# A change to a kernel

A Trainium2 kernel in raw Bass. Each change is traced through the code before it is run; then its result is given, and at the end why.

## The inputs

From the reference program:

~~~python
kernel_name = 'mk_vit_tower_cls_d2_tok_img1024_r4_761f64'
~~~

The reference program's inputs, by name, type and shape:

~~~text
x: float32 [16, 3, 96, 96]
cls_tok: float32 [1, 1, 256]
L0_tok_Wp: float32 [768, 256]
L0_tok_bp: float32 [256]
L0_tok_ln1_g: float32 [768]
L0_tok_ln1_b: float32 [768]
L0_tok_ln2_g: float32 [256]
L0_tok_ln2_b: float32 [256]
L0_attn_Wq: float32 [256, 256]
L0_attn_bq: float32 [256]
L0_attn_Wk: float32 [256, 256]
L0_attn_bk: float32 [256]
L0_attn_Wv: float32 [256, 256]
L0_attn_bv: float32 [256]
L0_attn_Wo: float32 [256, 256]
L0_attn_bo: float32 [256]
L0_ffn_centroids: float32 [8, 256]
L0_ffn_ln_g: float32 [8, 256]
L0_ffn_ln_b: float32 [8, 256]
L0_ffn_w1: float32 [8, 1024, 256]
L0_ffn_b1: float32 [8, 1024]
L0_ffn_w2: float32 [8, 256, 1024]
L0_ffn_b2: float32 [8, 256]
L1_attn_w_q: float32 [256, 256]
L1_attn_w_k: float32 [256, 256]
L1_attn_w_v: float32 [256, 256]
L1_attn_w_o: float32 [256, 256]
L1_ffn_router_w: float32 [256, 8]
L1_ffn_router_b: float32 [8]
L1_ffn_w1: float32 [8, 256, 2048]
L1_ffn_w2: float32 [8, 1024, 256]
~~~

## The kernel

This version passes the check below. Parts that the changes do not touch are left out, as marked.

~~~python
from contextlib import ExitStack
import numpy as np
import concourse.bass as bass
from concourse import mybir
P = 128
IMAGES, CHANNELS, SIDE, PATCH = 16, 3, 96, 16
GRID = SIDE // PATCH
SEQ = GRID * GRID + 1
TOKENS = IMAGES * SEQ
TILES = -(-TOKENS // P)
ROWS = TILES * P
D = 256
DC = D // P
PD = PATCH * PATCH * CHANNELS
PC = PD // P
HEADS, HD = 16, 16
PAIRS = IMAGES // 2
PW = 2 * SEQ
# ... lines 19 to 33 left out
SCALE = HD ** -0.5
# ... lines 35 to 43 left out
def constant_columns():
    p = np.arange(P)[:, None]
    token = np.arange(ROWS).reshape(TILES, P).T
    inv_freq = 1.0 / 10000.0 ** (np.arange(0, HD, 2, dtype=np.float32) / HD)
    angle = np.outer(np.arange(SEQ, dtype=np.float32), inv_freq.astype(np.float32))
    freq = (np.arange(P) % HD) // 2
    sign = np.where(np.arange(P) % 2 == 0, -1.0, 1.0)[:, None]
    q = np.arange(P) % QPAD
    causal = np.where(np.arange(SEQ)[None, :] > q[:, None], NEG, 0.0)
    valid = (token < TOKENS)
    image = np.where(valid, token // SEQ, -1)
    is_patch = valid & (token % SEQ != 0)
    flat = np.arange(ROWS)
    own_block = np.append(np.arange(EXPERTS - 1), LAST_BLOCK)
    tables = {
        "ident": np.eye(P),
        "minus_half": np.full((P, TILES), -0.5),
        "cos": np.cos(angle).T[freq],
# ... lines 62 to 67 stand in the diff
        "pad_slot": np.where(valid, 0, DUMP + token - TOKENS),
        "earlier": np.triu(np.ones((P, P)), 1),
        "ones": np.ones((P, P)),
        "first": (valid[:, :, None] * (EXPERTS - np.arange(EXPERTS))).reshape(P, -1),
        "full": np.broadcast_to(WIN * np.arange(1, 1 + SPILLS), (P, SPILLS)),
        "own_window": np.broadcast_to(WIN * own_block - 1, (P, EXPERTS)),
        "to_spill": np.broadcast_to(WIN * (STATIC - own_block), (P, EXPERTS)),
        "last_slot": WIN * LAST_BLOCK + p,
        "upto": np.broadcast_to(np.tril(np.ones((EXPERTS, EXPERTS))).reshape(-1), (P, EXPERTS * EXPERTS)),
# ... lines 77 to 84 stand in the diff
    for name, table in tables.items():
        where[name] = (at, at + table.shape[1])
        at += table.shape[1]
    join = lambda ts: np.concatenate([np.asarray(t, np.float32) for t in ts.values()], 1)
    return join(tables), join(row_tables), where
CONST, CONST_ROWS, CONST_AT = constant_columns()
CONST_FIRST = P + TILES
def vit_tower(nc, xp, cls_ln2b, Wp, ln1, bp, ln2_g, const, const_rows, wa0, ba0, wo0, bo0, cent, w1_0, w2_0, par_0, b2_0,
              wa1, router, router_b, w1_1, w2_1, out):
    with ExitStack() as ctx:
        def sb(name, shape, dt=F32):
            return ctx.enter_context(nc.sbuf_tensor(name, shape, dt))
        def sem(name):
            return ctx.enter_context(nc.semaphore(name))
        slots_in = nc.dram_tensor("slots_in", [SLOTS, D], F32)
        slots_out = nc.dram_tensor("slots_out", [SLOTS, D], F32)
        slot_row = nc.dram_tensor("slot_row", [P, TILES], F32)
        cst = sb("cst", [P, CONST.shape[1]])
        def table(name, rows=P):
# ... lines 104 to 110 stand in the diff
        earlier_b = sb("earlier_b", [P, P], BF16)
        ones_b = sb("ones_b", [P, P], BF16)
        arena = sb("arena", [P, RING0 * SLOT0])
        late = arena[:, EARLY0 * SLOT0:]
        patches = late[:, 0:TILES * PD].rearrange("p (t d) -> p t d", d=PD)
        wide = late[:, TILES * PD:TILES * PD + IMAGES * D]
        rest = late[:, TILES * PD + IMAGES * D:]
        patchT = wide[:, 0:PC * ROWS].rearrange("p (c n) -> p c n", n=ROWS)
        vD = wide[0:PW].rearrange("p (i d) -> p i d", d=D)
        wp_s = sb("wp_s", [P, PC, D])
# ... lines 121 to 138 left out
        vT = xd_z[:].rearrange("p a t d -> p (a t d)")[:, 0:DC * IMAGES * 2 * SEQ].rearrange(
            "p (c i o k) -> p c i o k", c=DC, i=IMAGES, o=2)
        xT = sb("xT", [P, DC, ROWS])
        oT = sb("oT", [P, DC, ROWS])
        xqb = sb("xqb", [P, TILES, D], BF16)
        xTb = sb("xTb", [P, DC, ROWS], BF16)
# ... lines 145 to 162 left out
        invT = sb("invT", [P, ROWS])
        wsum = sb("wsum", [P, 4])
        wmean = sb("wmean", [P, 4])
        wscale = sb("wscale", [P, 4])
        qk_scale = sb("qk_scale", [P, 1])
        qr, kr = (patches[:].rearrange("p t d -> p (t d)")[:, i * DC * ROWS:(i + 1) * DC * ROWS].rearrange("p (c n) -> p c n", n=ROWS)
                  for i in range(2))
        qW = sb("qW", [P, 2, DC, 2, QPAD])
        pT = rest[0:PW, 0:2 * 8 * P].rearrange("p (b g n) -> p b g n", b=2, g=8)
        vM = rest[0:PW, 2 * 8 * P:2 * 8 * P + 4 * D].rearrange("p (b j d) -> p b j d", b=2, j=2)
        kM = rest[:, 2 * 8 * P + 4 * D:2 * 8 * P + 4 * D + 16 * DC * SEQ].rearrange("p (b c j a k) -> p b c j a k", b=2, c=DC, j=2, a=4)
        sc = sb("sc", [P, 2, 2, 8 * SEQ])
# ... lines 175 to 181 stand in the diff
        gate = sb("gate", [P, TILES])
        r1 = sb("r1", [P, TILES, EXPERTS + 1])
        rsmall = sb("rsmall", [P, TILES])
        hot = sb("hot", [P, TILES + 1, EXPERTS], BF16)
        rank = sb("rank", [P, TILES, EXPERTS])
        cmp = sb("cmp", [P, 2 * TILES * IMAGES])
        nwin = sb("nwin", [P, EXPERTS])
        wend = sb("wend", [P, EXPERTS])
        wbeg = sb("wbeg", [P, EXPERTS])
        winexp = sb("winexp", [P, SPILLS + 3])
# ... lines 192 to 210 left out
        slot_of_token = sc[:].rearrange("p b r n -> p (b r n)")[:, 0:ROWS]
        psum = ctx.enter_context(nc.psum_tensor("psum", [P, 8, 512], F32))
        block = None
        S = {}
        def s(name):
            if name not in S:
                S[name] = sem(name)
            return S[name]
# ... lines 219 to 240 left out
        def loads(sp):
# ... lines 242 to 248 left out
            for dst, src in ((bp_s, bp), (ln2g_s, ln2_g)):
                sp.dma_start(dst[:], src.rearrange("(a d) -> a d", a=1).to_broadcast([P, D])).then_inc(s("in_rows"), 16)
            sp.dma_start(cls_s[:], cls_ln2b[:]).then_inc(s("in_rows"), 16)
            sp.dma_start(cst[:, CONST_FIRST:], const[:, CONST_FIRST:]).then_inc(s("in_const"), 16)
            sp.dma_start(cst_rows[:], const_rows[:]).then_inc(s("in_const"), 16)
# ... lines 254 to 289 left out
        def rows_vector(layer):
            kind, dst = (1, xd) if layer == 0 else (0, x)
            for i in range(ON_SCALAR, TILES):
                nc.vector.tensor_scalar(dst[:, i, :], h[:, i, :], mv[:, i, 0:1], rstd_both[:, kind, i:i + 1],
                                        ALU.subtract, ALU.mult).then_inc(s("rows_normed"), 1)
        def rows_scalar(act, layer):
            kind, dst = (1, xd) if layer == 0 else (0, x)
            act.wait_ge(s("shift_ready"), 1 + 2 * layer)
            for i in range(ON_SCALAR):
                nc.scalar.activation(dst[:, i, :], h[:, i, :], ACT.Identity, bias=shift_both[:, kind, i:i + 1],
# ... lines 300 to 306 left out
        def embed_vector(dve, do):
            nc.vector.memset(zero[:], 0.0).then_inc(s("zeros"), 1)
            do(nc.vector.memset(oT[:], 0.0))
# ... lines 310 to 328 left out
            for stage, i in EMBED_STAGES:
# ... lines 330 to 348 left out
                elif stage == "h":
# ... lines 350 to 352 left out
                    do(nc.vector.tensor_tensor(rstd_of("y", i), rstd_of("y", i), table("is_patch")[:, i:i + 1], ALU.mult))
# ... lines 354 to 370 left out
        def embed_gpsimd(pool):
            pool.wait_ge(s("in_first"), 16)
            for n, (kind, i) in enumerate(EMBED_POWERS):
                k = POWERS_OF[kind]
                pool.wait_ge(s("veps_ready"), n + 1)
                nc.gpsimd.tensor_tensor(rstd3[:, k, i:i + 1], veps3[:, k, i:i + 1], table("minus_half")[:, 0:1],
                                        ALU.pow).then_inc(s("rstd_ready"), 1)
        def two_banks(c):
            b = 2 * (c % 2)
            return psum[:, b:b + 2, :].rearrange("p b n -> p (b n)")[:, 0:ROWS]
# ... lines 381 to 385 left out
        def embed_scalar(act, do):
            act.wait_ge(s("in_embed"), 32)
            for c in range(PC):
                nc.scalar.activation(wpg_s[:, c, :], wp_s[:, c, :], ACT.Copy, scale=ln1_s[:, 0, c:c + 1]).then_inc(s("wpg_ready"), 1)
            for i in range(TILES):
                act.wait_ge(s("patchT_ps"), i + 1)
                nc.scalar.activation(patchT[:, :, i * P:(i + 1) * P], patch_banks(i).rearrange("p (c n) -> p c n", n=P),
                                     ACT.Copy).then_inc(s("patchT"), 1)
                if i == 0:
                    act.wait_ge(s("in_first"), 16)
                    nc.scalar.activation(identb[:], ident, ACT.Copy)
            act.wait_ge(s("in_const"), 32)
            nc.scalar.activation(earlier_b[:], table("earlier"), ACT.Copy)
            nc.scalar.activation(ones_b[:], table("ones"), ACT.Copy)
            nc.scalar.activation(causal_b[:], table("causal"), ACT.Copy).then_inc(s("identb_ready"), 1)
# ... lines 401 to 403 left out
        def turn_embedded_tensor(pe, i):
            pe.wait_ge(s("x_normed"), i + 1)
            for c in range(DC):
                last = nc.tensor.transpose(bank(turned_bank(i))[:, c * P:(c + 1) * P], x[:, i, c * P:(c + 1) * P], ident)
            last.then_inc(s("turned_ps"), 1)
        def turn_embedded_scalar(act, i):
            act.wait_ge(s("turned_ps"), i + 1)
            nc.scalar.activation(xT[:, :, i * P:(i + 1) * P], bank(turned_bank(i))[:, 0:DC * P].rearrange("p (c n) -> p c n", n=P),
                                 ACT.Copy).then_inc(s("turned"), 1)
        def embed_tensor(pe):
# ... lines 414 to 430 left out
            def row_constants(i):
                if i >= 2:
                    pe.wait_ge(s("h_made"), i - 1)
                nc.tensor.matmul(psum[:, 6 + i % 2, 0:D], patch_row[:, i * P:(i + 1) * P], cls_s[:],
# ... lines 435 to 469 left out
        def turn_scalar(act, dst, turned):
            for i in range(TILES):
                act.wait_ge(s("turned_ps"), turned * TILES + i + 1)
                nc.scalar.activation(dst[:, :, i * P:(i + 1) * P], psum[:, i, 0:DC * P].rearrange("p (c n) -> p c n", n=P),
                                     ACT.Copy).then_inc(s("turned"), 1)
        swapped = patches[:].rearrange("p t d -> p (t d)")[:, 2 * DC * ROWS:2 * DC * ROWS + 4 * HALF].rearrange("p (s n) -> p s n", n=HALF)
        def bank(b, parts=P):
            return psum[0:parts, b, :]
        def keep_warm(pe, b, count):
            for _ in range(count):
                nc.tensor.matmul(bank(b)[:, 0:8 * SEQ], identb[:], causal_b[:], start=True, stop=True)
        def attention(layer):
            done = layer * PAIRS
            read = layer * (PAIRS + 2) + 2
# ... lines 484 to 491 left out
            by_key = [("t", p) for p in range(PAIRS)]
# ... lines 493 to 504 left out
            def project_tensor(pe, first=0, end=len(units)):
                for n in range(first, end):
# ... lines 507 to 521 left out
                    if unit[0] == "t":
                        p = unit[1]
                        pe.wait_ge(s("v_read" + L), DC * (p // (PAIRS // 2) + 1))
                        for j in range(2):
                            for c in range(DC):
                                last = nc.tensor.transpose(
                                    unit_psum(n, PW)[:, j * D + c * P:j * D + (c + 1) * P],
# ... lines 529 to 535 left out
            def values_twice(c, half):
                return vT[:, c, half * IMAGES // 2:(half + 1) * IMAGES // 2, :, :]
            def twice(tokens):
                return tokens.rearrange("p (i o k) -> p i o k", o=1, k=SEQ).to_broadcast([P, IMAGES // 2, 2, SEQ])
# ... lines 540 to 550 left out
            def rotate_vector(dve, half):
                images = lambda a: a.rearrange("p (i k) -> p i k", k=SEQ)
                over_images = lambda name: table(name).rearrange("p (o k) -> p o k", o=1).to_broadcast([P, IMAGES // 2, SEQ])
# ... lines 554 to 578 left out
            def project_scalar(act):
                for n, unit in enumerate(units):
# ... lines 581 to 590 left out
                        act.wait_ge(s("unit" + L), n + 1)
                        nc.scalar.activation(rotated_part(turns.index(unit)), unit_psum(n)[:, 0:HALF], ACT.Identity,
                                             bias=ba0_s[:, g, c:c + 1]).then_inc(s("qk_read" + L), 1)
                    if unit[0] == "t":
                        p = unit[1]
                        act.wait_ge(s("unit" + L), n + 1)
                        nc.scalar.activation(vD[:, 2 * p:2 * p + 2, :], unit_psum(n, PW).rearrange("p (j d) -> p j d", d=D),
                                             ACT.Copy).then_inc(s("t_read" + L), 1)
            def scores_psum(buf):
                return psum[:, 2 * buf:2 * buf + 2, 0:8 * SEQ]
            def scores_tensor(pe, p, buf):
# ... lines 602 to 608 stand in the diff
                        rows = slice(64 * j, 64 * j + QPAD)
                        for r in range(2):
                            if layer == 0:
                                block = slice(64 * r, 64 * r + QPAD)
                                nc.tensor.matmul(bank(2 * buf + r)[rows, columns], identb[block, block], causal_b[block, columns],
                                                 start=True, stop=False)
                            last = nc.tensor.matmul(bank(2 * buf + r)[rows, columns], qW[64 * r:64 * r + 64, buf, c, j, :],
                                                    kM[64 * r:64 * r + 64, buf, c, j, :, :].rearrange("p a k -> p (a k)"),
                                                    start=(layer == 1), stop=True)
                last.then_inc(s("sc_ps"), 1)
            def early(p):
                return isinstance(p, int) and p < 2
            def turn_probs_tensor(pe, p, buf):
                pe.wait_ge(s("exp"), done + p + 1)
                if not (isinstance(p, int) and p == 0):
                    pe.wait_ge(s("pT_ready"), done + p)
                for g in range(8):
                    last = nc.tensor.transpose(bank(4 + g // 4, PW)[:, (g % 4) * P:(g % 4 + 1) * P],
                                               prob[:, buf, 2 * g:2 * g + 2, :].rearrange("p a k -> p (a k)"), ident)
                last.then_inc(s("pT_ps"), 1)
            def output_tensor(pe, p, buf):
                pe.wait_ge(s("pT_ready"), done + p + 1)
                pe.wait_ge(s("vM_ready"), done + p + 1)
                dst = bank(6 + buf)
                for g in range(8):
                    r, c, hp = g // 4, (g // 2) % 2, g % 2
                    row = 64 * r + 32 * hp
                    for j in range(2):
# ... lines 637 to 646 stand in the diff
                    project_tensor(pe, 0, LATE + 2)
                    pe.wait_ge(s("t_read" + L), PAIRS)
                    scores_tensor(pe, 0, 0)
                    project_tensor(pe, LATE + 2)
                    scores_tensor(pe, 1, 1)
                else:
                    project_tensor(pe)
                for kind in ("qk", "t", "v"):
                    pe.wait_ge(s(f"{kind}_read" + L), read_count(len(units), kind))
                if layer == 1:
                    keep_warm(pe, 6, 8)
                    scores_tensor(pe, 0, 0)
# ... lines 659 to 669 stand in the diff
                    if i == TILES - 1:
                        pe.wait_ge(s("pT_ready"), done + PAIRS)
                    for c in range(DC):
                        if layer == 0:
                            last = nc.tensor.matmul(tile_bank(i), oT[:, c, i * P:(i + 1) * P], wo0_s[:, c, :], start=(c == 0), stop=(c == DC - 1))
                        else:
                            last = nc.tensor.transpose(tile_bank(i)[:, c * P:(c + 1) * P], oT[:, c, i * P:(i + 1) * P], ident)
# ... lines 677 to 685 stand in the diff
                finish(3)
                keep_warm(pe, 5, 4)
                finish(4)
            def softmax_vector(dve, p, buf):
                heads = lambda a: a.rearrange("p r (n k) -> p r n k", k=SEQ)
                dve.wait_ge(s("sc_ps"), done + p + 1)
                nc.vector.reduce_max(smax[:, buf], heads(scores_psum(buf)), AX.X).then_inc(s("smax"), 1)
                dve.wait_ge(s("smax"), done + p + 1)
                if not early(p):
                    dve.wait_ge(s("exp"), done + p - 1)
# ... lines 696 to 714 stand in the diff
                    residual_bias_vector(dve, do)
                else:
# ... lines 717 to 731 stand in the diff
                if not early(p):
                    pool.wait_ge(s("sc_ps"), done + p - 1)
                pair = lambda a: a[:, :, bass.ds(p * PW, PW)].rearrange("p c (j k) -> p c j k", k=SEQ)
                nc.gpsimd.tensor_copy(qW[:, buf, :, :, 0:SEQ], pair(qr))
                for c in range(DC):
                    last = nc.gpsimd.tensor_tensor(
                        kM[:, buf, c, :, :, :],
                        kr[:, c, bass.ds(p * PW, PW)].rearrange("p (j o k) -> p j o k", o=1, k=SEQ).to_broadcast([P, 2, 4, SEQ]),
                        table("head4").rearrange("p (o a u) -> p o a u", o=1, u=1).to_broadcast([P, 2, 4, SEQ]), ALU.mult)
                last.then_inc(s("kM_ready"), 1)
            def gpsimd(pool):
# ... lines 743 to 747 left out
                if layer == 0:
                    add_gpsimd(pool, 1)
                pool.wait_ge(s("rotated") if layer == 0 else s("qk_read" + L), len(turns))
                with pool.Fori(2, PAIRS // 2) as u:
                    for b in range(2):
                        spread_gpsimd(pool, u * 2 + b, b)
            def mask_values_scalar(act, p, buf):
                act.wait_ge(s("o_read"), read + p - 1)
                of_heads = lambda a, odd: a.rearrange("p j (n a d) -> p (j n) a d", a=2, d=HD)[:, :, odd, :]
                for odd in range(2):
# ... lines 758 to 763 stand in the diff
                    if not early(p):
                        act.wait_ge(s("pT_ps"), done + p - 1)
                    nc.scalar.activation(prob[:, buf].rearrange("p n k -> p (n k)"), sc[:, buf].rearrange("p r n -> p (r n)"), ACT.Exp,
                                         scale=SCALE if layer == 0 else qk_scale[:, 0:1]).then_inc(s("exp"), 1)
                    if not (isinstance(p, int) and p == 0):
# ... lines 769 to 777 stand in the diff
                act.wait_ge(s("t_read" + L), PAIRS)
                step(0, 0)
                step(1, 1)
                with act.Fori(1, PAIRS // 2 - 1) as u:
                    for b in range(2):
# ... lines 783 to 788 stand in the diff
        def moe(layer):
            L = f"_m{layer}"
            F1 = FF * (1 + layer)
            w1, w2 = (w1_0, w2_0) if layer == 0 else (w1_1, w2_1)
            logit_w = cent_s if layer == 0 else router_s
            HC = F1 // P
            SLOT, EARLY, RING = (SLOT0, EARLY0, RING0) if layer == 0 else (SLOT1, EARLY1, RING1)
            LOOPED, EXTRA, LAST = STATIC % RING, EXPERTS % RING, (EXPERTS - 1) % RING
            def w1_slot(slot):
                return arena[:, slot * SLOT:slot * SLOT + DC * F1]
            def w2_slot(slot):
# ... lines 800 to 808 left out
            def tail_windows(engine, body):
                engine.wait_ge(s("table"), 1 + layer)
                count, pairs = load_count(engine), load_pairs(engine)
                with engine.Fori(0, pairs) as u:
# ... lines 813 to 816 left out
            def logits_tensor(pe):
                def logits(i):
                    pe.wait_ge(s("turned"), (1 + layer) * TILES + i + 1)
                    for c in range(DC):
                        last = nc.tensor.matmul(bank(7)[:, i * EXPERTS:(i + 1) * EXPERTS], xT[:, c, i * P:(i + 1) * P],
# ... lines 822 to 829 left out
                keep_warm(pe, 6, 8)
                pe.wait_ge(s("hot"), 1 + layer)
                ranks = bank(5)[:, 0:(TILES + 1) * EXPERTS]
# ... lines 833 to 837 left out
                keep_warm(pe, 4, 4)
            def route_vector(dve, do):
# ... lines 840 to 845 left out
                logits = bank(7)[:, 0:TILES * EXPERTS].rearrange("p (t e) -> p t e", e=EXPERTS)
# ... lines 847 to 857 left out
                do(nc.vector.tensor_tensor(mark, mark, table("first").rearrange("p (t e) -> p t e", e=EXPERTS), ALU.mult))
# ... lines 859 to 869 left out
                ranks = bank(5)[:, 0:TILES * EXPERTS].rearrange("p (t e) -> p t e", e=EXPERTS)
                do(nc.vector.scalar_tensor_tensor(out=rank[:], in0=ranks, scalar=1.0, in1=picked, op0=ALU.add, op1=ALU.mult))
                for b in range(2):
                    for i in range(TILES):
                        nc.vector.tensor_scalar(chosen[:, i, b * WIN:(b + 1) * WIN], table("slot"), rank[:, i, b:b + 1], None,
                                                ALU.is_equal).then_inc(s("chosen"), 1)
                counts = bank(5)[:, TILES * EXPERTS:(TILES + 1) * EXPERTS]
                c5 = cmp[:, 0:EXPERTS * SPILLS].rearrange("p (e t) -> p e t", t=SPILLS)
                placed = do.post(nc.vector.tensor_tensor(mark, rank[:], per_expert(table("own_window")), ALU.add))
                do(nc.vector.tensor_tensor(c5, counts.rearrange("p (e o) -> p e o", o=1).to_broadcast([P, EXPERTS, SPILLS]),
                                           table("full").rearrange("p (o t) -> p o t", o=1).to_broadcast([P, EXPERTS, SPILLS]), ALU.is_gt))
                do(nc.vector.reduce_sum(nwin[:], c5, AX.X))
                c8 = cmp[:, EXPERTS * SPILLS:EXPERTS * (SPILLS + EXPERTS)].rearrange("p (e f) -> p e f", f=EXPERTS)
                do(nc.vector.tensor_tensor(c8, table("upto").rearrange("p (e f) -> p e f", f=EXPERTS),
# ... lines 884 to 886 left out
                do(nc.vector.scalar_tensor_tensor(out=wbeg[:], in0=wbeg[:], scalar=float(WIN), in1=table("to_spill"), op0=ALU.mult, op1=ALU.add))
# ... lines 888 to 893 left out
                do(nc.vector.tensor_tensor(slot_f[:], slot_f[:], table("pad_slot"), ALU.add))
                nc.vector.tensor_copy(slot_i[:], slot_f[:]).then_inc(s("slots"), 1)
            def tables_vector(dve, do):
                cw = cmp[:, 0:(SPILLS + 2) * EXPERTS].rearrange("p (w e) -> p w e", e=EXPERTS)
                do(nc.vector.tensor_tensor(cw, wend[:].rearrange("p (o e) -> p o e", o=1).to_broadcast([P, SPILLS + 2, EXPERTS]),
                                           table("window").rearrange("p (w o) -> p w o", o=1).to_broadcast([P, SPILLS + 2, EXPERTS]), ALU.is_le))
# ... lines 900 to 912 left out
                dve.sem_inc(s("table"), 1)
# ... lines 914 to 919 left out
                do(nc.vector.reciprocal(gate[:], gate[:]))
# ... lines 921 to 932 left out
            def dispatch_gpsimd(pool):
# ... lines 934 to 937 left out
                for i in range(TILES):
                    pool.indirect_dma_start(out=slots_in[:, :], out_offset=bass.IndirectOffsetOnAxis(ap=slot_i[:, i:i + 1], axis=0),
                                            in_=rows[:, i, :], in_offset=None).then_inc(s("dispatched" + L), 16)
                def store(w, u, b):
                    pool.wait_ge(s("z_ready" + L), w + 1)
                    pool.dma_start(slots_out[bass.ds(w * WIN, WIN), :], zw[:, b, :]).then_inc(s(f"z_stored{b}" + L), 16)
# ... lines 944 to 949 left out
                nc.gpsimd.tensor_tensor(stored[:], table("ones")[0:1, 0:1], table("ones")[0:1, 0:1], ALU.mult).then_inc(s("all_stored"), 1)
                pool.wait_ge(s("all_stored"), layer + 1)
                for i in range(TILES):
                    pool.indirect_dma_start(out=z[:, i, :], out_offset=None, in_=slots_out[:, :],
                                            in_offset=bass.IndirectOffsetOnAxis(ap=slot_gi[:, i:i + 1], axis=0)).then_inc(s(f"z_back{i}"), 16)
            def load_weights(sp, e, slot):
                for dst, src in ((w1_slot(slot), w1), (w2_slot(slot), w2)):
                    sp.dma_start(dst, src[bass.ds(e, 1), :, :].rearrange("e p n -> (e p) n")).then_inc(s(f"w_in{slot}" + L), 16)
# ... lines 958 to 964 left out
            def load_b2(sp, e, b):
                if layer == 0:
                    sp.dma_start(b2_s[:, b, :], b2_0[bass.ds(e, 1), :].to_broadcast([P, D])).then_inc(s(f"b2_in{b}"), 16)
            def weights_sync(sp):
                sp.wait_ge(s("o_ps"), (1 + layer) * PAIRS)
# ... lines 970 to 976 left out
                sp.dma_start(slot_of_token, slot_row.rearrange("p t -> (p t)").rearrange("(a n) -> a n", a=1).to_broadcast([P, ROWS])).then_inc(s("row_in"), 16)
# ... lines 978 to 989 left out
                def load(w, u, b, slot, spilt):
                    e = sp.value_load(winexp_i[0:1, bass.ds(spilt, 1)], min_val=0, max_val=EXPERTS - 1)
                    sp.wait_ge(s("xw_used" + L), u * 2 + EXPERTS)
                    sp.dma_start(xw[:, b, :], slots_in[bass.ds(w * WIN, WIN), :]).then_inc(s(f"xw_in{b}" + L), 16)
                    if layer == 0:
                        sp.wait_ge(s("hid_ready" + L), (w - 1) * FC)
                        sp.dma_start(par_s[:, EXPERTS if b == 1 else STATIC, :], par_0[bass.ds(e, 1), :, :].rearrange("e p n -> (e p) n")).then_inc(s(f"par_in{b}"), 16)
# ... lines 997 to 1001 left out
                sp.wait_ge(s("table"), 1 + layer)
                count, pairs = load_count(sp), load_pairs(sp)
                with sp.Fori(0, pairs) as u:
# ... lines 1005 to 1010 left out
            def turned_rows(b):
                return bank(7 * b)[:, 0:DC * P]
            def expert_tensor(pe):
# ... lines 1014 to 1026 left out
                def hidden(rows, slot, hids):
                    w1v = w1_slot(slot).rearrange("p (k f) -> p k f", f=F1)
                    for f in range(FC):
# ... lines 1030 to 1033 left out
                        for part in range(1 + layer):
                            for k in range(DC):
                                last = nc.tensor.matmul(bank(1 + f % 4)[:, part * WIN:(part + 1) * WIN],
# ... lines 1037 to 1039 left out
                def output(into, slot, hids):
                    w2v = w2_slot(slot).rearrange("p (f n) -> p f n", n=D)
                    for f in range(FC):
                        pe.wait_ge(s("hid_ready" + L), hids + f + 1)
                        last = nc.tensor.matmul(bank(into)[:, 0:D], hid[:, f, :], w2v[:, f, :], start=(f == 0), stop=(f == FC - 1))
# ... lines 1045 to 1080 left out
                for i in range(TILES):
                    nc.tensor.matmul(bank(1 + i)[:, 0:D], in_last[:, i * P:(i + 1) * P], zw_last[:], start=True, stop=True).then_inc(s("y_moe"), 1)
            def expert_vector(dve, do):
                def rows_out(b, turned_count, hids, gains, dst=None):
# ... lines 1085 to 1088 left out
                    dst = xwT[:, b] if dst is None else dst
                    if layer == 0:
                        for c in range(DC):
                            last = nc.vector.tensor_scalar(dst[:, c, :], turned[:, c, :], par_s[:, gains, c:c + 1],
                                                           par_s[:, gains, DC + c:DC + c + 1], ALU.mult, ALU.add)
                    else:
                        last = nc.vector.tensor_copy(dst, turned)
                    last.then_inc(s("xwT_ready" + L), 1)
                def gated(b, acts):
                    for f in range(FC):
                        dve.wait_ge(s("act_ready" + L), acts + f + 1)
                        nc.vector.tensor_tensor(hid[:, f, :], bank(1 + f % 4)[:, WIN:2 * WIN], act_a[:, f % 2, :],
                                                ALU.mult).then_inc(s("hid_ready" + L), 1)
                def rows_back(b, done, stored_count, b2_count):
                    dve.wait_ge(s("win_done" + L), done)
                    if stored_count is not None:
                        dve.wait_ge(s(f"z_stored{b}" + L), stored_count)
                    if layer == 0:
                        dve.wait_ge(s(f"b2_in{b}"), b2_count)
                        nc.vector.tensor_tensor(zw[:, b, :], bank(5 + b)[:, 0:D], b2_s[:, b, :], ALU.add).then_inc(s("z_ready" + L), 1)
                    else:
                        nc.vector.tensor_copy(zw[:, b, :], bank(5 + b)[:, 0:D]).then_inc(s("z_ready" + L), 1)
# ... lines 1111 to 1113 left out
                for e in range(STATIC):
# ... lines 1115 to 1129 left out
                    if e == 2:
                        dve.wait_ge(s("row_in"), 16 + 16 * layer)
                        nc.vector.tensor_scalar(in_last[:].rearrange("k (t p) -> k t p", p=P), slot_of_token.rearrange("k (p t) -> k t p", t=TILES), table("last_slot"), None, ALU.is_equal).then_inc(s("in_last"), 1)
# ... lines 1133 to 1149 left out
                if layer == 0:
                    dve.wait_ge(s("in_moe0"), 48)
                    nc.vector.tensor_tensor(zw_last[:], bank(0)[:, 0:D], b2_last, ALU.add).then_inc(s("z_last"), 1)
                else:
                    nc.vector.tensor_copy(zw_last[:], bank(0)[:, 0:D]).then_inc(s("z_last"), 1)
                    do.until(add_gathered(TILES - 1))
                return add_gathered
            def expert_scalar(act):
                def window(acts, done, gains):
                    for f in range(FC):
                        act.wait_ge(s("hid_ps" + L), acts + f + 1)
                        src = bank(1 + f % 4)[:, 0:WIN]
                        if layer == 0:
                            if f == 0 and done is not None:
                                act.wait_ge(s("win_done" + L), done)
                            last = nc.scalar.activation(hid[:, f, :], src, ACT.Relu, bias=par_s[:, gains, 2 * DC + f:2 * DC + f + 1])
                            last.then_inc(s("hid_ready" + L), 1)
                        else:
                            if done is not None:
# ... lines 1169 to 1190 left out
        def weight_means_vector(dve):
            dve.wait_ge(s("wsum_ps"), 1)
            nc.vector.tensor_scalar(wbar[:], bank(5)[:, 484:500].rearrange("p (a e) -> p a e", e=EXPERTS), -1.0 / D, None,
                                    ALU.mult).then_inc(s("wbar_ready"), 1)
            nc.vector.tensor_scalar(wmean[:], bank(5)[:, 500:504], 1.0 / (D * D), 1e-5, ALU.mult, ALU.max).then_inc(s("wmean_ready"), 1)
        def weight_scales_vector(dve, do):
            dve.wait_ge(s("wmean_ready"), 1)
            do(nc.vector.reciprocal(wscale[:], wmean[:]))
# ... lines 1199 to 1202 left out
            do(nc.vector.tensor_tensor(qk_scale[:], wmean[:, 0:1], wmean[:, 1:2], ALU.mult))
            do(nc.vector.tensor_scalar(qk_scale[:], qk_scale[:], SCALE, None, ALU.mult))
        def quant_weights_vector(dve, do, part):
# ... lines 1206 to 1213 left out
            if part == 2:
                dve.sem_inc(s("wq1_ready"), 1)
        def quant_weights_tensor(pe):
# ... lines 1217 to 1220 left out
            for a, columns in enumerate((cent_s, router_s)):
                for c in range(DC):
                    nc.tensor.matmul(bank(5)[:, 484 + a * EXPERTS:484 + (a + 1) * EXPERTS], table("ones"), columns[:, c, :],
                                     start=(c == 0), stop=(c == DC - 1))
            nc.tensor.matmul(bank(5)[:, 500:504], table("ones"), wsum[:], start=True, stop=True).then_inc(s("wsum_ps"), 1)
        def image_sums(kinds):
            return bank(7)[:, 0:kinds * IMAGES].rearrange("p (a m) -> p a m", m=IMAGES)
        def of_tokens_vector(dve, do, tag, kinds, into):
            dve.wait_ge(s("img_ps" + tag), 1)
            picked = cmp[:, 0:TILES * kinds * IMAGES].rearrange("p (t a m) -> p t a m", a=kinds, m=IMAGES)
            own = table("of_image").rearrange("p (t m) -> p t m", m=IMAGES)
            for a in range(kinds):
                last = do.post(nc.vector.tensor_tensor(picked[:, :, a, :], own, image_sums(kinds)[:, a:a + 1, :].to_broadcast([P, TILES, IMAGES]),
# ... lines 1234 to 1236 left out
        def gains_vector(dve, do, top, scale):
            do(nc.vector.tensor_tensor(amax[:], high[:], scale, ALU.mult))
            do(nc.vector.tensor_scalar(amax[:], amax[:], 1e-5, None, ALU.max))
            inverted = do.post(nc.vector.reciprocal(act_s[:], amax[:]))
# ... lines 1241 to 1260 left out
        def quant_rows_vector(dve, do, add):
# ... lines 1262 to 1274 left out
            do(nc.vector.reciprocal(stat2[:, :, 0], veps[:]))
            nc.vector.tensor_tensor(stat2[:, :, 1], stat2[:, :, 0], mv[:, :, 1], ALU.mult).then_inc(s("stat_x1"), 1)
            for i in range(TILES):
                dve.wait_ge(s("centred_rows"), i + 1)
                extremes = do.post(nc.vector.tensor_reduce(high[:, i:i + 1], x[:, i, :], AX.X, ALU.max, apply_absolute_value=True))
                if i == 1:
                    of_tokens_vector(dve, do, "_x1", 1, tokstat[:, :, 0:1])
                    nc.vector.tensor_scalar(veps_both[:, 1], tokstat[:, :, 0], 1.0 / SEQ, EPS, ALU.mult, ALU.add).then_inc(s("veps_ready"), 1)
# ... lines 1283 to 1288 left out
        def quant_out_vector(dve, do):
# ... lines 1290 to 1298 left out
            for i in range(TILES):
                do.post(nc.vector.tensor_reduce(high[:, i:i + 1], tile_bank(i), AX.X, ALU.max))
                if i == 2:
                    of_tokens_vector(dve, do, "_o1", 2, tokstat[:])
                    do(nc.vector.tensor_scalar(tokstat[:], tokstat[:], 1.0 / SEQ, None, ALU.mult))
# ... lines 1304 to 1319 left out
        def quant_tensor(pe, tag):
            if tag == "_x1":
                pe.wait_ge(s("z_back3"), 16)
            keep_warm(pe, 6, WARM_MATMULS)
            pe.wait_ge(s("stat" + tag), 1)
            statistics = [stat2[:, :, 1]] if tag == "_x1" else [mv[:, :, 0], stat2[:, :, 1]]
            for a, values in enumerate(statistics):
                for i in range(TILES):
                    last = nc.tensor.matmul(image_sums(2)[:, a, :], values[:, i:i + 1].to_broadcast([P, P]),
                                            table("of_image")[:, i * IMAGES:(i + 1) * IMAGES], start=(i == 0), stop=(i == TILES - 1))
            last.then_inc(s("img_ps" + tag), 1)
            keep_warm(pe, 6, WARM_MATMULS)
# ... lines 1332 to 1336 left out
            for i in range(TILES):
# ... lines 1338 to 1343 left out
                if tag == "_x1":
                    keep_warm(pe, 4, 1)
# ... lines 1346 to 1351 left out
        def quant_scalar(act, tag):
            def scaled(i):
                if tag == "_x1":
                    made = nc.scalar.activation(z[:, i, :], x[:, i, :], ACT.Copy, scale=act_s[:, i:i + 1])
# ... lines 1356 to 1358 left out
            def channel_major(i):
                act.wait_ge(s("xqT_ps" + tag), i + 1)
                nc.scalar.activation(xTb[:, :, i * P:(i + 1) * P], turned_bf16(i).rearrange("p (c n) -> p c n", n=P),
                                     ACT.Copy).then_inc(s("xqT" + tag), 1)
            act.wait_ge(s("gain" + tag), 1)
            scaled(1)
            if tag == "_x1":
                nc.scalar.activation(spread[:], inv_s[:].rearrange("p (t o) -> p t o", o=1).to_broadcast([P, TILES, P]),
                                     ACT.Copy).then_inc(s("spread"), 1)
            scaled(3)
            for i in range(TILES):
                channel_major(i)
                if i == 0 and tag == "_x1":
                    act.wait_ge(s("invT_ps"), 1)
                    nc.scalar.activation(invT[:], two_banks(0), ACT.Copy).then_inc(s("invT_ready"), 1)
# ... lines 1374 to 1389 left out
        def _(pool):
            powers = [NORMS]
            def power(kind=0):
                pool.wait_ge(s("veps_ready"), powers[0] + 1)
                nc.gpsimd.tensor_tensor(rstd_both[:, kind], veps_both[:, kind], table("minus_half"), ALU.pow).then_inc(s("rstd_ready"), 1)
# ... lines 1395 to 1445 left out
        def _(dve):
# ... lines 1447 to 1456 left out
            def add_expert(i):
                do.until(add_gathered(i))
                dve.wait_ge(s("y_moe"), i + 1)
                return nc.vector.scalar_tensor_tensor(out=h[:, i, :], in0=bank(1 + i)[:, 0:D], scalar=gate[:, i:i + 1], in1=h[:, i, :],
# ... lines 1461 to 1465 left out
            do(nc.vector.tensor_scalar(rsmall[:], inv_s[:], wmean[:, 3:4], None, ALU.mult))
# ... lines 1467 to 1473 left out
            for i in range(TILES):
                dve.wait_ge(s("y_moe"), TILES + i + 1)
                nc.vector.scalar_tensor_tensor(out=h[:, i, :], in0=bank(1 + i)[:, 0:D], scalar=gate[:, i:i + 1], in1=h[:, i, :],
                                               op0=ALU.mult, op1=ALU.add).then_inc(s("out_ready"), 1)
def kernel(**inputs):
# ... lines 1479 to 1481 left out
    def rows(w):
        return w.reshape(w.shape[0] // P, P, *w.shape[1:]).swapaxes(0, 1)
    def col(v):
        return v.reshape(-1, P).T
    patches = a["x"].reshape(IMAGES, CHANNELS, GRID, PATCH, GRID, PATCH).transpose(0, 2, 4, 3, 5, 1).reshape(IMAGES, SEQ - 1, PD)
    xp = np.zeros((ROWS, PD), np.float32)
    xp[:TOKENS].reshape(IMAGES, SEQ, PD)[:, 1:] = patches
    wq, wk, wv = a["L0_attn_Wq"], a["L0_attn_Wk"], a["L0_attn_Wv"]
    bq, bk, bv = a["L0_attn_bq"], a["L0_attn_bk"], a["L0_attn_bv"]
    e1 = a["L0_ffn_w1"].transpose(0, 2, 1).reshape(EXPERTS, DC, P, FF).transpose(0, 2, 1, 3)
    e2 = a["L0_ffn_w2"].transpose(0, 2, 1).reshape(EXPERTS, FC, P, D).transpose(0, 2, 1, 3)
    f1 = a["L1_ffn_w1"].reshape(EXPERTS, DC, P, 2 * FF).transpose(0, 2, 1, 3)
    f2 = a["L1_ffn_w2"].reshape(EXPERTS, FC, P, D).transpose(0, 2, 1, 3)
    by_expert = lambda v: v.reshape(EXPERTS, -1, P).transpose(0, 2, 1)
    arrays = {
        "xp": rows(xp),
        "cls_ln2b": np.stack([a["cls_tok"].reshape(D), a["L0_tok_ln2_b"]]),
# ... lines 1499 to 1509 left out
        "w1_0": e1.reshape(EXPERTS, P, DC * FF),
        "w2_0": e2.reshape(EXPERTS, P, FC * D),
# ... lines 1512 to 1516 left out
        "w1_1": f1.reshape(EXPERTS, P, DC * 2 * FF),
        "w2_1": f2.reshape(EXPERTS, P, FC * D),
# ... lines 1519 to 1528 left out
    return got.results[0]["out"].reshape(IMAGES, SEQ, D)
~~~

## The check

Each version is built for the chip and then run in the instruction-level simulator with its race detector on. The run must end, and the outputs must be finite and agree with the reference within bounds. A version can fail by a data race, a semaphore race, a deadlock, NaN or inf, wrong values, a read of memory that it has not written, or a refusal by the build. The simulator fills memory that was never written with NaN and refuses most reads of bytes that still belong to an earlier tile.

## Change 1, to the kernel above

~~~diff
--- before.py
+++ after.py
@@ -62,6 +62,7 @@
         "sin": sign * np.sin(angle).T[freq],
         "causal": np.tile(causal, (1, 8)),
         "head4": ((p // HD) % 4 == np.arange(4)[None, :]),
+        "head_sum": (np.arange(46)[None, :] == 14 + p // SEQ),
         "head2": ((p // SEQ) == (np.arange(D)[None, :] // HD) % 2),
         "of_image": (image[:, :, None] == np.arange(IMAGES)).reshape(P, -1),
         "is_patch": is_patch,
@@ -77,8 +78,11 @@
         "slot": np.broadcast_to(1 + np.arange(WIN), (P, WIN)),
         "window": np.broadcast_to(np.arange(SPILLS + 2), (P, SPILLS + 2)),
     }
+    row, chunk = np.arange(P)[None, :], np.arange(DC)[:, None]
+    head_of_row = (8 * (row // 64) + 4 * chunk + 2 * ((row // 32) % 2) + (row // HD) % 2).reshape(-1)
     row_tables = {
         "image_of": (flat // SEQ)[None, :] == np.arange(IMAGES)[:, None],
+        "head_rows": (head_of_row[None, :] == np.arange(IMAGES)[:, None]),
         "patch_row": np.pad(np.stack([(flat % SEQ == 0), (flat % SEQ != 0)]), ((0, IMAGES - 2), (0, 0))),
     }
     where, at = {}, 0
@@ -104,7 +108,7 @@
             a, b = CONST_AT[name]
             return cst[0:rows, a:b]
         cst_rows = sb("cst_rows", CONST_ROWS.shape)
-        image_of, patch_row = cst_rows[:, 0:ROWS], cst_rows[0:2, ROWS:2 * ROWS]
+        image_of, head_rows, patch_row = cst_rows[:, 0:ROWS], cst_rows[:, ROWS:ROWS + DC * P], cst_rows[0:2, ROWS + DC * P:]
         ident = table("ident")
         identb = sb("identb", [P, P], BF16)
         causal_b = sb("causal_b", [P, 8 * SEQ], BF16)
@@ -175,7 +179,7 @@
         prob = sb("prob", [P, 2, HEADS, SEQ])
         hid = prob[:].rearrange("p b n k -> p (b n k)")[:, 0:FC * WIN].rearrange("p (f n) -> p f n", n=WIN)
         smax = sb("smax", [P, 2, 2, 8])
-        srec = sb("srec", [P, DC * PW])
+        srec = sb("srec", [HEADS, 2, PW])
         lg = sb("lg", [P, TILES, EXPERTS])
         lmax = sb("lmax", [P, TILES])
         lexp = sb("lexp", [P, TILES, EXPERTS])
@@ -602,7 +606,7 @@
                 pe.wait_ge(s("kM_ready"), done + p + 1)
                 if not early(p):
                     pe.wait_ge(s("sc_read"), done + p - 1)
-                keep_warm(pe, 2 * buf, 2 + 2 * layer)
+                keep_warm(pe, 2 * buf, 1)
                 for c in range(DC):
                     columns = slice(c * 4 * SEQ, (c + 1) * 4 * SEQ)
                     for j in range(2):
@@ -637,10 +641,18 @@
                         nc.tensor.matmul(dst[row:row + 32, c * PW + j * SEQ:c * PW + (j + 1) * SEQ],
                                          vM[:, buf, j, c * P + row:c * P + row + 32],
                                          pT[:, buf, g, 64 * j:64 * j + SEQ], start=True, stop=True, tile_position=(0, row))
-                    last = nc.tensor.matmul(dst[row:row + 32, (DC + c) * PW:(DC + c + 1) * PW], table("head2", PW)[:, 0:2 * HD],
+                for g in range(8):
+                    last = nc.tensor.matmul(dst[0:32, 2 * DC * PW:(2 * DC + 1) * PW], table("head_sum", PW)[:, 14 - 2 * g:46 - 2 * g],
                                             pT[:, buf, g, :].rearrange("p (j q) -> p j q", j=2)[:, :, 0:SEQ],
-                                            start=True, stop=True, tile_position=(0, row))
+                                            start=(g == 0), stop=(g == 7), tile_position=(0, 0))
                 last.then_inc(s("o_ps"), 1)
+            def sums_ready(pe, p):
+                pe.wait_ge(s("srec"), done + p + 1)
+            def spread_sums_tensor(pe, p, buf):
+                for c in range(DC):
+                    last = nc.tensor.matmul(bank(6 + buf)[:, (DC + c) * PW:(DC + c + 1) * PW], head_rows[:, c * P:(c + 1) * P],
+                                            srec[:, buf, :], start=True, stop=True)
+                last.then_inc(s("rec_ps"), 1)
             def tensor(pe):
                 pe.wait_ge(s("identb_ready"), 1)
                 if layer == 0:
@@ -659,11 +671,21 @@
                     scores_tensor(pe, 1, 1)
                 keep_warm(pe, 6, 10)
                 turn_probs_tensor(pe, 0, 0)
-                with pe.Fori(1, PAIRS // 2) as u:
+                for p in (2, 3):
+                    scores_tensor(pe, p, p % 2)
+                    if p == 3:
+                        sums_ready(pe, 0)
+                    turn_probs_tensor(pe, p - 1, 1 - p % 2)
+                    if p == 3:
+                        spread_sums_tensor(pe, 0, 0)
+                    output_tensor(pe, p - 2, p % 2)
+                with pe.Fori(2, PAIRS // 2) as u:
                     for b in range(2):
                         p = u * 2 + b
                         scores_tensor(pe, p, b)
+                        sums_ready(pe, p - 3)
                         turn_probs_tensor(pe, p - 1, 1 - b)
+                        spread_sums_tensor(pe, p - 3, 1 - b)
                         output_tensor(pe, p - 2, b)
                 def finish(i):
                     pe.wait_ge(s("o_read"), read + min(PAIRS, -(-(i + 1) * P // PW)))
@@ -677,9 +699,15 @@
                     last.then_inc(s("finished" + L), 1)
                 pe.wait_ge(s("sc_read"), done + PAIRS - 1)
                 finish(0)
+                sums_ready(pe, PAIRS - 3)
+                spread_sums_tensor(pe, PAIRS - 3, 1)
                 turn_probs_tensor(pe, PAIRS - 1, 1)
                 output_tensor(pe, PAIRS - 2, 0)
                 output_tensor(pe, PAIRS - 1, 1)
+                sums_ready(pe, PAIRS - 2)
+                spread_sums_tensor(pe, PAIRS - 2, 0)
+                sums_ready(pe, PAIRS - 1)
+                spread_sums_tensor(pe, PAIRS - 1, 1)
                 finish(1)
                 finish(2)
                 keep_warm(pe, 5, 4)
@@ -696,19 +724,19 @@
                 nc.vector.tensor_tensor(heads(sc[:, buf]), heads(scores_psum(buf)),
                                         smax[:, buf].rearrange("p r (n o) -> p r n o", o=1).to_broadcast([P, 2, 8, SEQ]),
                                         ALU.subtract).then_inc(s("sc_read"), 1)
+            def sums_vector(dve, p, buf):
+                dve.wait_ge(s("o_ps"), done + p + 1)
+                nc.vector.reciprocal(srec[:, buf, :], bank(6 + buf, HEADS)[:, 2 * DC * PW:(2 * DC + 1) * PW]).then_inc(s("srec"), 1)
             def output_vector(dve, p, buf):
-                dve.wait_ge(s("o_ps"), done + p + 1)
-                nc.vector.reciprocal(srec[:], bank(6 + buf)[:, DC * PW:2 * DC * PW]).then_inc(s("srec"), 1)
-                dve.wait_ge(s("srec"), done + p + 1)
+                dve.wait_ge(s("raw"), done + p + 1)
+                dve.wait_ge(s("rec_ps"), done + p + 1)
                 dst = oT[:, :, bass.ds(p * PW, PW)]
-                raw = bank(6 + buf)[:, 0:DC * PW].rearrange("p (c n) -> p c n", n=PW)
-                rec = srec[:].rearrange("p (c n) -> p c n", n=PW)
+                rec = bank(6 + buf)[:, DC * PW:2 * DC * PW].rearrange("p (c n) -> p c n", c=DC)
                 if layer == 0:
-                    nc.vector.tensor_tensor(dst, raw, rec, ALU.mult).then_inc(s("o_read"), 1)
+                    nc.vector.tensor_tensor(dst, rec, dst, ALU.mult).then_inc(s("o_read"), 1)
                 else:
-                    nc.vector.scalar_tensor_tensor(out=dst, in0=raw, scalar=wmean[:, 2:3], in1=rec, op0=ALU.mult,
+                    nc.vector.scalar_tensor_tensor(out=dst, in0=rec, scalar=wmean[:, 2:3], in1=dst, op0=ALU.mult,
                                                    op1=ALU.mult).then_inc(s("o_read"), 1)
-                dve.wait_ge(s("o_read"), read + p + 1)
             def vector(dve, do):
                 if layer == 0:
                     rotate_vector(dve, 0)
@@ -717,15 +745,24 @@
                     project_vector(dve)
                 for p in range(2):
                     softmax_vector(dve, p, p)
-                    nc.vector.memset(srec[:, 0:1], 0.0).then_inc(s("o_read"), 1)
+                    dve.sem_inc(s("o_read"), 1)
                 if layer == 0:
                     rotate_vector(dve, 1)
                 dve.wait_ge(s("o_read"), read)
-                with dve.Fori(1, PAIRS // 2) as u:
+                for p in (2, 3):
+                    softmax_vector(dve, p, p % 2)
+                    if p == 3:
+                        output_vector(dve, 0, 0)
+                    sums_vector(dve, p - 2, p % 2)
+                with dve.Fori(2, PAIRS // 2) as u:
                     for b in range(2):
                         p = u * 2 + b
                         softmax_vector(dve, p, b)
-                        output_vector(dve, p - 2, b)
+                        output_vector(dve, p - 3, 1 - b)
+                        sums_vector(dve, p - 2, b)
+                output_vector(dve, PAIRS - 3, 1)
+                sums_vector(dve, PAIRS - 2, 0)
+                sums_vector(dve, PAIRS - 1, 1)
                 output_vector(dve, PAIRS - 2, 0)
                 output_vector(dve, PAIRS - 1, 1)
             def spread_gpsimd(pool, p, buf):
@@ -758,6 +795,10 @@
                     last = nc.scalar.activation(of_heads(vM[:, buf], odd), of_heads(vD[:, bass.ds(p * 2, 2), :], odd), ACT.Copy,
                                                 scale=table("head2", PW)[:, odd * HD:odd * HD + 1])
                 last.then_inc(s("vM_ready"), 1)
+            def raw_scalar(act, p, buf):
+                act.wait_ge(s("o_ps"), done + p + 1)
+                nc.scalar.activation(oT[:, :, bass.ds(p * PW, PW)], bank(6 + buf)[:, 0:DC * PW].rearrange("p (c n) -> p c n", c=DC),
+                                     ACT.Copy).then_inc(s("raw"), 1)
             def scalar(act):
                 def step(p, buf):
                     act.wait_ge(s("sc_read"), done + p + 1)
@@ -769,9 +810,9 @@
                         mask_values_scalar(act, p - 1, 1 - buf)
                     if isinstance(p, int) and p == PAIRS - 1:
                         mask_values_scalar(act, p, buf)
+                    if not early(p):
+                        raw_scalar(act, p - 2, buf)
                     act.wait_ge(s("pT_ps"), done + p + 1)
-                    if not early(p):
-                        act.wait_ge(s("o_ps"), done + p - 1)
                     nc.scalar.activation(pT[:, buf], psum[0:PW, 4:6, :].rearrange("p b (g n) -> p (b g) n", n=P),
                                          ACT.Copy).then_inc(s("pT_ready"), 1)
                 project_scalar(act)
@@ -783,6 +824,8 @@
                         step(u * 2 + b, b)
                 step(PAIRS - 2, 0)
                 step(PAIRS - 1, 1)
+                raw_scalar(act, PAIRS - 2, 0)
+                raw_scalar(act, PAIRS - 1, 1)
             return tensor, vector, gpsimd, scalar, swap_sync
         attn0 = attention(0)
         attn1 = attention(1)
~~~

### Trace

1. Hunks in order.
- Constants: `head_sum` [128, 46] joins the tables and `head_rows` [16, 256] joins the row tables. The `cst_rows` slices are re-cut.
- `srec` becomes [16, 2, 74].
- `keep_warm` before the scores shrinks to 1.
- `output_tensor`: eight accumulated sum matmuls go into bank 6+buf, rows 0:32, columns 296:370. New `sums_ready` and `spread_sums_tensor` follow (`rec_ps`, columns 148:296).
- `tensor`: pairs 2 and 3 are peeled, and spreads are placed one pair late, with a new tail.
- Vector: `sums_vector` is new, and `output_vector` waits for `raw` and `rec_ps` and works in place on `oT`. The memset becomes `sem_inc`; the loop is peeled and outputs lag by three.
- Scalar: `raw_scalar` (bank 6+buf to `oT`, `raw`) is added in `step` and twice at the end, and the old `o_ps` wait is removed.

2. Sizes: SEQ=37, PW=74, DC=2, ROWS=640, PAIRS=8. `cst_rows` is 640+256+640 wide, in the order image_of, head_rows, patch_row. The slices 0:640, 640:896 and 896: match, and `in_const` already loads the whole table. Bank use ends at column 370 of 512.

3. Does `head_sum` select the right head? Slice `14 - 2g : 46 - 2g` is 32 wide, and column m is one where m = 2g + p//37. With p < 74 that is heads 2g and 2g+1, the two that `prob[:, buf, 2 * g:2 * g + 2, :]` turned. For g=0 it is 14:46 and for g=7 it is 0:32, both in range. `head_of_row` gives 8r+4c+2hp+a, matching r=g//4, c=(g//2)%2, hp=g%2. Values are right.

4. Accumulation: the sums start at g=0 on quadrant 0 after all raw matmuls of that bank, each a closed group. The PSUM page says a starting matmul clears bits and not data, so the raw data survives. The spread's start=True comes after the sums group is closed. Sound.

5. Operands: `tensor_tensor(dst, rec, dst)` has one PSUM input and one SBUF input, as has the layer 1 form. The reciprocal reads rows 0:16, all written by the sums (M=32). Both are legal. Old `oT` contents: ACT writes only after `o_ps`, which PE raises for layer 1 after its layer 0 `finish` matmuls, and those complete in program order. The memset of `oT` precedes DVE's `sc_read`, which ACT waits for. Closed.

6. Is bank 6+buf shared without order? ACT `raw_scalar(p)` and DVE `sums_vector(p)` both wait only for `o_ps >= done+p+1` and then read the same bank on partitions 0:16. Then PE's spread(p-3) waits for `srec` p-2, `exp` p and `pT_ready` p-1. ACT's `raw_scalar(p-3)` follows exp(p-1) in step(p-1), so PE may write columns 148:296 while ACT reads 0:148. The bytes are disjoint, but the Trainium skill's PSUM page counts any two engines on one bank and quadrant at one time as a collision, reads against reads included. This depends on timing, so it stands as a possible B.

7. First trips of the waits, layer 0 (done=0, read=2).
- PE p=2: scores(2), turn(1), output(0) gives `o_ps`=1.
- DVE: softmax(2), then sums(0) gives `srec`=1.
- ACT step(2): exp(2); mask(1) waits `o_read >= 2`, met by the two `sem_inc`; raw(0) gives `raw`=1; then it waits for `pT_ps` 3.
- PE p=3: scores(3), `srec` 1, turn(2) gives `pT_ps`=3, spread(0) gives `rec_ps`=1, then output(1) after `vM_ready` 2.
- DVE p=3: softmax(3), output(0) with raw 1 and rec 1 gives `o_read`=3, then sums(1).
- ACT step(3): mask(2) waits `o_read >= 3`, met.

8. Middle trip p=5. ACT step(5): mask(4) waits `o_read >= 2+4-1 = 5`, so outputs 0 to 2 are needed. DVE runs output(2) in its trip 5, needing `raw >= 3` (raw(2), from step(4)) and `rec_ps >= 3` (PE's spread(2) in trip 5, after turn(4)). ACT has made exp(4) and pT(3). The trip moves.

9. Last trip, step(7, 1). Its printed order is exp(7), `mask_values_scalar(act, p - 1, 1 - buf)` for 6, then `if isinstance(p, int) and p == PAIRS - 1: mask_values_scalar(act, p, buf)` for 7, and only then `raw_scalar(act, p - 2, buf)`, which is raw(5). mask(6) waits `o_read >= 2+6-1 = 7`, so outputs 0 to 4. output(4) is in DVE trip 7, with raw(4) from step(6). Met.

10. mask(7) waits `o_read >= 2+7-1 = 8`. The two early increments plus six outputs make 8, so output(5) must finish. That is DVE's `output_vector(dve, PAIRS - 3, 1)`, which begins with `dve.wait_ge(s("raw"), done + p + 1)`, that is `raw >= 6`. Steps 2 to 6 gave raw(0) to raw(4), a value of 5. Can anything else raise `raw`? Its only increment is in `raw_scalar`, and the sixth sits behind mask(7) in ACT's own program.

11. Could an extra `o_read` save it? `read = layer * (PAIRS + 2) + 2` allots exactly two early increments and eight outputs per layer, and DVE performs outputs in order. ACT waits for `o_read` 8, and DVE waits for `raw` 6, which ACT makes later. The old `output_vector(5)` needed only `o_ps` 6, so that cycle did not exist.

12. The rest of the tail: PE also stalls, since output(7) needs `vM_ready` 8 from mask(7). No engine can break the cycle, and gpsimd has no part in these semaphores.

13. Weighing: the cycle of steps 9 to 11 is certain on every schedule and closes in the last pair of layer 0. The shared bank of step 6 comes earlier in program order but depends on overlap and on whether bank-level access is reported. The forecast is a deadlock, with a PSUM bank conflict as the lesser alternative.

Verdict before the run: it deadlocks (chance of passing: 3 in 100).

### Result

The version failed with a data race.

~~~text
PsumBankConflict: PSUM bank conflict (core 0): Activation READ(psum) and the earlier DVE READ(psum) both use PSUM bank 6, partitions 0-31, and nothing orders them: the earlier instruction is DVE instruction #126 and engine Activation is only synchronized with DVE instructions through #125.
Prior Instruction I-4751 : DVE Reciprocal wait:S[o_ps]>=1 out=[dt.float32@srec_set:[[148, 16], [1, 74]]] in=[dt.float32@psum_set+3368:[[4096, 16], [1, 74]]]  update:S[srec]++1
Current Instruction I-1110 : ACT Activation out=[dt.float32@oT_set:R[Activation_tmp_1108][[1280, 128], [640, 2], [1, 74]]] in=[dt.float32@psum_set+3072:[[4096, 128], [1, 148]], 0, 1, 0] func=ActivationFunctionType.Copy  update:S[raw]++1
~~~

## Trying a fix

Step 6 found this: for pair 0, DVE's `Reciprocal` and Activation's copy to `oT` both wait only for `o_ps`, then read bank 6. A repair must order Reciprocal, copy, then PE's spread. Steps 9 to 11 hold too, so `raw_scalar` must precede the last mask.

~~~diff
--- before.py
+++ after.py
@@ -649,4 +649,5 @@
             def sums_ready(pe, p):
                 pe.wait_ge(s("srec"), done + p + 1)
+                pe.wait_ge(s("raw"), done + p + 1)
             def spread_sums_tensor(pe, p, buf):
                 for c in range(DC):
@@ -797,4 +798,5 @@
                 last.then_inc(s("vM_ready"), 1)
             def raw_scalar(act, p, buf):
+                act.wait_ge(s("srec"), done + p + 1)
                 act.wait_ge(s("o_ps"), done + p + 1)
                 nc.scalar.activation(oT[:, :, bass.ds(p * PW, PW)], bank(6 + buf)[:, 0:DC * PW].rearrange("p (c n) -> p c n", c=DC),
@@ -809,8 +811,8 @@
                     if not (isinstance(p, int) and p == 0):
                         mask_values_scalar(act, p - 1, 1 - buf)
+                    if not early(p):
+                        raw_scalar(act, p - 2, buf)
                     if isinstance(p, int) and p == PAIRS - 1:
                         mask_values_scalar(act, p, buf)
-                    if not early(p):
-                        raw_scalar(act, p - 2, buf)
                     act.wait_ge(s("pT_ps"), done + p + 1)
                     nc.scalar.activation(pT[:, buf], psum[0:PW, 4:6, :].rearrange("p b (g n) -> p (b g) n", n=P),
~~~

Each bank 6+buf now passes from PE to DVE, Activation, PE and DVE in turn, and the next output is held by `vM_ready`. The new waits might close a cycle, but trip p needs only raw(p-3) on PE and srec(p-2) on Activation, both made earlier. In the tail raw(5) comes before mask(7), so `o_read` can reach 8. The remaining risk is a fault in left-out lines or wrong values that the stop hid. Chance of passing: 85 in 100.

The patched version passed the check.

The pass confirms that the patched kernel is ordered, ends and gives right values; it was not run on a chip. The patch cures the fault, giving up the overlap of the two reads and of the spread with the copy. Try 1's "must order Reciprocal, copy, then PE's spread" is too strict for the reads: the copy could also come first. The try's "both made earlier" holds by trip only for raw(p-3). DVE makes srec(p-2) in the same trip p, after output(p-3) and after PE's output(p-2). Nothing in that chain waits for raw(p-2), so the new wait closes no cycle. No run tested the spread wait or the moved copy alone.

## Why change 1 failed

The deciding rule is on the Trainium skill's PSUM page: two engines on one bank and quadrant must be ordered, disjoint columns and read against read included. Before the change, only DVE read the output in the printed pair loop; ACT's `step` waited for `o_ps` without reading these banks. A chip would be harmed whenever the two reads overlap: the page measured error 1004 and wrong data for ScalarE reads against VectorE reads.

The trace in hindsight. Step 6 reached the pair but closed with "This depends on timing, so it stands as a possible B". Its second pair, PE's spread against ACT's copy, is truly unordered too, and the patched version's wait for `raw` in `sums_ready` orders it. Step 13 weighed the fault by overlap and by whether bank-level access is reported. The check names a race detector, and the printed waits leave the pair unordered on every schedule; step 13 itself noted that it comes earlier in program order.

The deadlock of steps 9 to 11 recounts correctly. The failing run did not reach it, because the conflict at pair 0 was reported first. The patched version lacks it, since `raw_scalar(act, p - 2, buf)` now stands between the two masks: mask(6) needs only output(4), and raw(5) is made before mask(7) waits for output(5).

To carry over. When a change gives a second engine an access, even a read, to a PSUM bank and quadrant that another engine uses, check that one access is ordered after the other has completed, directly or through a chain of waits. A wait by both on their shared producer does not order them. Rank a missing order by where it is first met, because the detector does not need the two accesses to overlap.
